# A change to a kernel

A Trainium2 kernel in raw Bass. Each change is traced through the code before it is run; then its result is given, and at the end why.

## The inputs

From the reference program:

~~~python
kernel_name = 'mk_hybrid_d1_jaxref_r8_d2a28d'
~~~

The reference program's inputs, by name, type and shape:

~~~text
L0_attn_a_x: float32 [32, 256, 128]
L0_attn_a_W_qkv: float32 [384, 128]
L0_attn_a_b_qkv: float32 [384]
L0_attn_a_W_out: float32 [128, 128]
L0_attn_a_b_out: float32 [128]
L0_attn_b_Wq: float32 [128, 128]
L0_attn_b_Wk: float32 [128, 128]
L0_attn_b_Wv: float32 [128, 128]
L0_attn_b_Wp: float32 [128, 128]
L0_attn_b_pos_emb_k: float32 [256, 8]
L0_ffn_gate_w: float32 [32, 128]
L0_ffn_gate_bias: float32 [32]
L0_ffn_w_gate: float32 [32, 64, 128]
L0_ffn_w_up: float32 [32, 64, 128]
L0_ffn_w_down: float32 [32, 128, 64]
L0_ffn_sh_gate: float32 [128, 128]
L0_ffn_sh_up: float32 [128, 128]
L0_ffn_sh_down: float32 [128, 128]
~~~

## The kernel

This version passes the check below. Parts that the changes do not touch are left out, as marked.

~~~python
import concourse.bass as bass
from concourse import mybir
from contextlib import ExitStack
BATCH, T, D = 32, 256, 128
P = 128
HALVES = T // P
H = 16
HD = D // H
TOPK = int(T * 0.3)
NE, NI = 32, 64
EB = NE * NI // P
NBLK = EB + 1
NG, GSZ = 8, NE // 8
REL = 128
# ... lines 15 to 17 left out
J = 8
# ... lines 19 to 27 left out
class Own:
    def __init__(self, eng, sem):
        self.eng, self.sem, self.n = eng, sem, 0
    def mark(self, ins):
        ins.then_inc(self.sem, 1)
        self.n += 1
        return self.n
    def need(self, n):
        self.eng.wait_ge(self.sem, n)
    def link(self, ins):
        self.need(self.mark(ins))
    def end(self):
# ... lines 40 to 42 left out
        self.eng.sem_clear(self.sem)
        self.n = 0
def build(nc, x, W_qkv, b_qkv, W_out, b_out, Wq, Wk, Wv, Wp, pos, gate_w, gate_bias,
# ... lines 46 to 50 left out
    AX = mybir.AxisListType.X
    ctx = ExitStack()
    with ctx:
        def sb(name, shape, dt=f32):
            return ctx.enter_context(nc.sbuf_tensor(name, shape, dt))
        def sem(name):
            return ctx.enter_context(nc.semaphore(name))
        bank = [ctx.enter_context(nc.psum_tensor(f"bank{i}", [P, 512], f32)) for i in range(8)]
        misc = bank[6:8]
        xres = sb("xres", [P, BATCH * HALVES, D])
# ... lines 61 to 68 left out
        bo = sb("bo", [P, D])
# ... lines 70 to 79 left out
        gbias = sb("gbias", [P, NE])
# ... lines 81 to 83 left out
        half_pow = sb("half_pow", [P, HALVES])
        eps_t = sb("eps_t", [P, HALVES])
        stats = sb("stats", [P, HALVES, 6])
        mv = sb("mv", [P, HALVES, 2])
        vareps = sb("vareps", [P, HALVES])
        rstd = sb("rstd", [P, HALVES])
        xn = sb("xn", [P, HALVES, D])
        xT = sb("xT", [P, T])
# ... lines 92 to 101 left out
        GT = 16
        NB4 = 4
        actx = ctx.enter_context(ExitStack())
        def ab(name, shape, dt=f32):
            return actx.enter_context(nc.sbuf_tensor(name, shape, dt))
        SS = ab("SS", [P, NB4, GT, T])
        spare = SS[:, 2:4, :, :].rearrange("p a t k -> p (a t k)")
        stage = spare[:, 0:3 * EB * P].rearrange("p (w k c) -> p w k c", w=3, k=EB)
        pext = spare[0:HD, 3 * EB * P:3 * EB * P + 2 * T + J]
        WGROUPS = 3 * EB // 4
        sctx = ctx.enter_context(ExitStack())
        def sb_setup(name, shape):
            return sctx.enter_context(nc.sbuf_tensor(name, shape, f32))
        nat = sb_setup("nat", [P, 11, P])
        gnat = sb_setup("gnat", [NE, D])
        pnat = sb_setup("pnat", [P, 2, HD])
        s_ones = sem("s_ones")
        s_const = sem("s_const")
# ... lines 120 to 125 stand in the diff
        s_trc = sem("s_trc")
        s_rep = sem("s_rep")
        s_pext = sem("s_pext")
        s_px = sem("s_px")
        s_setv = sem("s_setv")
        b_egd = b_qkv.rearrange("(w r e g d) -> w e g d r", w=3, r=2, e=2, g=4)
        x_dram = x.rearrange("b (h p) d -> p (b h) d", p=P)
        out_dram = out.rearrange("b (h p) d -> p (b h) d", p=P)
# ... lines 134 to 144 stand in the diff
                    for g in range(4):
                        row = PAD32 * g + PAD16 * e
                        sp.dma_start(bqs[row:row + HD, :, e], b_egd[0, e, g], allow_slow_non_contiguous=True).then_inc(s_w, 16)
# ... lines 148 to 162 stand in the diff
                    pool.memset(ident[:, :], 0.0), pool.memset(mask_h16[:, :], 1.0),
                    pool.memset(half_pow[:, :], -0.5), pool.memset(eps_t[:, :], EPS),
                ]
                one[-1].then_inc(s_ones, 1)
                pool.wait_ge(s_ones, 1)
                pool.affine_select(out=ident[:, :], in_=ident[:, :], compare_op=ALU.not_equal, fill=1.0, base=0,
                                   pattern=[[-1, P]], channel_multiplier=1)
                pool.affine_select(out=mask_h16[:, :], in_=mask_h16[:, :], compare_op=ALU.is_ge, fill=0.0, base=0,
                                   pattern=[[-HD, H]], channel_multiplier=1).then_inc(s_ones, 1)
                pool.wait_ge(s_ones, 2)
                pool.affine_select(out=mask_h16[:, :], in_=mask_h16[:, :], compare_op=ALU.is_ge, fill=0.0, base=HD - 1,
                                   pattern=[[HD, H]], channel_multiplier=-1).then_inc(s_const, 1)
# ... lines 175 to 181 stand in the diff
                        last.then_inc(s_tr, 1)
                nc.tensor.transpose(bank[5][:, 0:NE], gnat[:, :], ident[0:NE, 0:NE])
                for k in range(2):
                    last = nc.tensor.transpose(bank[4][0:HD, 64 + k * P:64 + (k + 1) * P], pnat[:, k, :], ident[:, :])
# ... lines 186 to 191 stand in the diff
            @block.vector
            def _(dve):
                own = Own(dve, sem("set_own"))
                nc.vector.memset(bqs[:, :, :], 0.0).then_inc(s_setv, 1)
                nc.vector.memset(wksT[:, :, :], 0.0)
                own.link(nc.vector.memset(wqsT[:, :, :], 0.0))
                NJ = 11
                def put(n, src):
# ... lines 200 to 219 left out
                mid = T - J + (J - 1) - REL
# ... lines 221 to 224 left out
                nc.vector.tensor_copy(pext[:, mid + 2 * REL:], pext[:, mid + 2 * REL - 1:mid + 2 * REL].to_broadcast([HD, tail])).then_inc(s_pext, 1)
# ... lines 226 to 230 left out
        def norm_dve(dve, own, b, s):
            rows = xres[:, bass.ds(b * HALVES, HALVES), :]
# ... lines 233 to 237 left out
            n.then_inc(s["mv"], 1)
            dve.wait_ge(s["rstd"], b + 1)
# ... lines 240 to 242 left out
            n.then_inc(s["xn"], 1)
        def norm_pool(pool, own, b, s):
            pool.wait_ge(s["mv"], b + 1)
            own.link(pool.tensor_tensor(vareps[:, :], mv[:, :, 1], eps_t[:, :], ALU.add))
            pool.tensor_tensor(rstd[:, :], vareps[:, :], half_pow[:, :], ALU.pow).then_inc(s["rstd"], 1)
            own.end()
        def sems(tag, names):
            return {n: sem(f"{tag}_{n}") for n in names.split()}
# ... lines 251 to 272 left out
        mxs = ab("mxs", [P, NB4, GT])
        acc = ab("acc", [P, 3, NB4, GT])
        nt = ab("nt", [P, 2, GT])
        tmp = ab("tmp", [P, GT])
        shift = ab("shift", [P, GT])
        hi_t = ab("hi_t", [P, 2, GT])
        kk = ab("kk", [P, 2, GT])
        osum = ab("osum", [P, 2, T])
        rinv8 = ab("rinv8", [P, HALVES, 8])
        zt = ab("zt", [P, 2, T])
# ... lines 283 to 293 stand in the diff
        ones128 = ab("ones128", [P, 1])
# ... lines 295 to 301 stand in the diff
        PT = bank[3:5]
        O = bank[5]
        o_all = O[:, 0:HALVES * H * VW].rearrange("p (n w) -> p n w", w=VW)
        def runs(t, lag=0, n=GROUPS):
            return not isinstance(t, int) or 0 <= t - lag < n
        def first(t, n):
            return isinstance(t, int) and t == n
        def wait(eng, sm, v):
            if not (isinstance(v, int) and v <= 0):
                eng.wait_ge(sm, v)
        M0, M1 = misc
        USES = ({"xT": -1, "q0": -1, "q1": -1, "k": -1, "qn": -1, "qtok": -1, "oT": 2, "mom": -1, "v": -1},
                {"n0": 2, "f0": 1, "ktok": -1, "gram": -1, "n1": 2, "f1": 1, "y": 2})
        def before(m, b, what):
            order = USES[m]
            first = sum(lag == -1 for lag in order.values())
# ... lines 318 to 335 left out
        def m0_before(b, what):
            return before(0, b, what)
# ... lines 338 to 347 left out
            with eng.Fori(*BODY) as i:
                for u in range(4):
                    step(i * 4 + u, i * 2 + u // 2, u)
            for i in (BODY[1], BODY[1] + 1):
                for u in range(4):
                    if 4 * i + u <= GROUPS + 3:
                        step(4 * i + u, 2 * i + u // 2, u)
        with nc.Block() as block:
# ... lines 356 to 365 stand in the diff
                                                half_p[:, :].rearrange("p (i h) -> p i h", i=HALVES), ALU.pow))
                    pool.tensor_scalar(kap[:, par, :, :], sig[:, par, :, :], 1.0 / (T ** 0.5 * T * DENS), None, ALU.mult)
                    own.link(pool.tensor_scalar(nt0[:, par, :, :], sig[:, par, :, :], -Z0 / T ** 0.5, None, ALU.mult))
                    pool.sem_inc(s["u0"], 2)
                def biased_rows(n):
                    wait(pool, s["m0c"], n + 1)
                    pool.sem_inc(s["pgate"], 1)
                    pool.tensor_tensor(qtok[:, :, :], qtok[:, :, :], bq[:, :].unsqueeze(1).to_broadcast([P, HALVES, D]), ALU.add).then_inc(s["qrows"], 1)
                front(0)
                pool.memset(half_p[:, :], 0.5)
                pool.memset(ones128[:, :], 1.0)
                pool.memset(mask_bd[:, :, :], 1.0).then_inc(s["ini"], 1)
                pool.wait_ge(s["ini"], 1)
                pool.affine_select(out=mask_bd[:, :, :], in_=mask_bd[:, :, :], compare_op=ALU.is_ge, fill=0.0, base=0,
                                   pattern=[[-HD, H], [0, HD]], channel_multiplier=1).then_inc(s["ini"], 1)
                pool.iota(iota[:, :, :], [[0, GT], [1, 15]], base=1, channel_multiplier=0,
                          allow_small_or_imprecise_dtypes=True)
                pool.wait_ge(s["ini"], 2)
                pool.affine_select(out=mask_bd[:, :, :], in_=mask_bd[:, :, :], compare_op=ALU.is_ge, fill=0.0, base=HD - 1,
                                   pattern=[[HD, H], [0, HD]], channel_multiplier=-1).then_inc(s["ini"], 1)
                biased_rows(5)
                guess(0, 0)
                own.end()
                def step(t, b, u):
                    par, even = u // 2 % 2, u % 2 == 0
                    bb = t // 2 if isinstance(t, int) else b
                    ahead = not isinstance(bb, int) or 0 <= bb < BATCH - 1
                    def move(k, done, prev, out):
                        wait(pool, s["signs"], signs(t, ("c1", "c2")[k]))
                        kp = kap[:, par, 8 * (u % 2):8 * (u % 2) + 8, :].rearrange("p h i -> p (h i)")
                        pool.sem_inc(s["pgate"], 1)
                        own.link(pool.tensor_scalar(shift[:, :], acc[:, k, u, :], float(T - 2 * TARGET), -0.5 * GAIN[k], ALU.add, ALU.mult))
                        own.link(pool.tensor_tensor(shift[:, :], shift[:, :], kp, ALU.mult))
                        pool.tensor_tensor(out, prev, shift[:, :], ALU.add).then_inc(s[done], 1)
                        pool.wait_ge(s[done], t + 1)
                    def xrow2(b):
                        if isinstance(b, int):
                            return xres[:, b * HALVES:(b + 1) * HALVES, :]
                        return xres[:, bass.ds(b * HALVES, HALVES), :]
                    def outsiders(lag, heads):
                        if not runs(t, lag):
                            return
                        for h in heads:
                            wait(pool, s["pused"], 8 * (t - lag) + h - 3)
                            pool.sem_inc(s["pgate"], 1)
                            for i in range(HALVES):
                                c = 2 * h + i
                                last = pool.tensor_scalar(gone[:, h % 4, i, :], SS[:, (u - lag) % 4, c, :], mid[:, (u - lag) % 4, 0, c:c + 1], 0.0,
                                                          ALU.subtract, ALU.min)
# ... lines 415 to 425 stand in the diff
                    if runs(t):
                        move(0, "u1", nt0[:, par, 8 * (u % 2):8 * (u % 2) + 8, :].rearrange("p h i -> p (h i)"), nt[:, 0, :])
                    if not even and ahead:
                        biased_rows(m0_before(bb, "qtok"))
                    if runs(t, 2):
                        wait(pool, s["okay"], t - 1)
                    outsiders(2, (0, 1))
# ... lines 433 to 435 left out
                    if not even and ahead:
                        guess(bb + 1, (par + 1) % 2)
                    outsiders(2, (4, 5))
                    if even and runs(bb, 0, BATCH):
                        wait(pool, s["m0c"], m0_before(bb - 1, "v") + 1)
                        wait(pool, s["pv"], 4 * (t - 2))
                        pool.sem_inc(s["pgate"], 1)
                        pool.tensor_tensor(vaug4[:, par, :, :, 0:HD],
                                           vraw[:, :, :].rearrange("p (t h) d -> p t h d", t=HALVES),
                                           bv[:, :].rearrange("p (h d) -> p h d", d=HD).unsqueeze(1).to_broadcast([P, HALVES, H, HD]),
                                           ALU.add).then_inc(s["vput"], 1)
                        wait(pool, s["xn"], bb + 1)
                        pool.sem_inc(s["pgate"], 1)
                        rows = xrow2(bb)
                        pool.tensor_tensor(rows, rows, bo[:, :].unsqueeze(1).to_broadcast([P, HALVES, D]), ALU.add).then_inc(s["biased"], 1)
                    if u == 3:
                        own.end()
# ... lines 453 to 458 stand in the diff
                    sp.dma_start(px[HD * n:HD * n + HD, :], pext[:, J - 1 - j:J - 1 - j + T + (A - 1) * J]).then_inc(s_px, 16)
                def step(t, b, u):
                    par = u // 2 % 2
                    if not runs(t):
                        return
                    wait(sp, s["evac"], GT * t + GT)
                    sp.sem_inc(s["spgate"], 1)
                    wait(sp, s["pused"], 8 * (t - 3))
                    sp.sem_inc(s["spgate"], 1)
                    sp.dma_start(max_rows, mxs[:, u, :]).then_inc(s["copied"], 16)
                    sp.dma_start(q4x[:, u, :, :], q4[:, par, 2 * (u % 2):2 * (u % 2) + 2, :]).then_inc(s["copied"], 16)
                    sp.dma_start(k4x[:, u, :], k4[:, par, u % 2, :]).then_inc(s["copied"], 16)
                    wait(sp, s["copied"], COPIED * (t + 1))
                    sp.sem_inc(s["spgate"], 1)
                    rows = max_rows.rearrange("q (e g i) -> e g i q", e=2, i=HALVES)
                    for e in range(2):
                        sp.dma_start(q4x[HD + PAD16 * e:P:PAD32, u, e, :].rearrange("g (i q) -> g i q", i=HALVES), rows[e],
                                     allow_slow_non_contiguous=True).then_inc(s["turned"], 16)
                    wait(sp, s["turned"], TURNED * (t + 1))
                    sp.sem_inc(s["spgate"], 1)
                schedule(sp, step)
            @block.tensor
            def _(pe):
                def use0(n):
                    wait(pe, s["m0c"], n)
                def use1(n):
                    wait(pe, s["m1c"], n)
                def turn_x(b, n):
                    pe.wait_ge(s["xn"], b + 1)
# ... lines 488 to 502 left out
                def queries(n):
                    use0(n)
                    nc.tensor.matmul(M0[:, 0:T], wqT_a[:, :], xT[:, :], start=True, stop=True).then_inc(s["m0"], 1)
# ... lines 506 to 529 left out
                wait(pe, s["m0c"], 5)
                k_rows(0)
                q_rows(5)
                pe.wait_ge(s["ini"], 3)
                moments(1)
                wait(pe, s["m1c"], 2)
                spreads(6)
                values(7)
                def rows(h):
                    return slice(PAD32 * (h % 4), PAD32 * (h % 4 + 1))
                def free_bank(t, h):
                    wait(pe, s["evac"], GT * t + (-2, 0)[h] if h < 2 else GT * t + 2 * h - 4)
# ... lines 542 to 554 left out
                def step(t, b, u):
                    even = u % 2 == 0
                    bb = t // 2 if isinstance(t, int) else b
                    front = not isinstance(bb, int) or 0 <= bb < BATCH - 1
                    def judged():
                        wait(pe, s["failed"], t - 1)
                        use1(m1_before(bb, "f0" if even else "f1"))
                        nc.tensor.matmul(M1[0:1, 0:GT + 1], ones128[:, :], fail[:, :], start=True, stop=True).then_inc(s["m1"], 1)
# ... lines 563 to 565 left out
                    def remove(h, k):
# ... lines 567 to 569 left out
                        if k == HALVES - 1:
                            last.then_inc(s["pused"], 1)
                    def weigh(g, v, h):
                        if not runs(g):
                            return
                        wait(pe, s["pt"], 8 * g + h + 2)
                        if h == 0:
                            wait(pe, s["oc"], g)
                            wait(pe, s["vput"], bb - 1 if even else bb)
# ... lines 579 to 583 left out
                        last.then_inc(s["pv"], 1)
                    def turn_weights(groups):
                        for n in groups:
                            pe.wait_ge(s_stage, 48)
                            wait(pe, s["wtc"], n - 1)
                            for k in range(4):
                                last = nc.tensor.transpose(PT[n % 2][:, k * P:(k + 1) * P], stage[:, n // 4, 4 * (n % 4) + k, :], ident[:, :])
                            last.then_inc(s["wt"], 1)
                    def turn_sums():
                        wait(pe, s["oc"], t - 3)
# ... lines 594 to 598 left out
                    def turn_o():
                        pe.wait_ge(s["on"], 2 * (bb - 1))
# ... lines 601 to 604 left out
                    def project_o():
                        wait(pe, s["m0c"], m0_before(bb, "oT") + 1)
# ... lines 607 to 611 left out
                    if first(t, 1):
                        pe.wait_ge(s["wtc"], WGROUPS)
                    for d in range(4):
# ... lines 615 to 624 left out
                        if d == 2 and front:
                            if even:
                                project(1, m0_before(bb, "q1"))
                            else:
                                wait(pe, s["m1c"], m1_before(bb, "gram") + 1)
                                spreads(m0_before(bb, "mom"))
                        if runs(g):
                            wait(pe, s["turned"], TURNED * (g + 1))
                            wait(pe, s["pt"], 8 * g + a)
# ... lines 634 to 662 left out
                        if d == 3:
                            if even and front:
                                wait(pe, s["m0c"], m0_before(bb, "k") + 1)
# ... lines 666 to 674 left out
            def _(act):
                own = Own(act, s["aown"])
                def take_x(n):
# ... lines 678 to 680 left out
                    nc.scalar.activation(xTc[:, :], xT[:, :], ACT.Identity, bias=xsum[:, 1:2]).then_inc(s["m0c"], 1)
                def take_q(m, b, par, n):
                    wait(act, s["m0"], n + 1)
                    wait(act, s["copied"], COPIED * 2 * (b - 1))
# ... lines 685 to 689 left out
                    last.then_inc(s["m0c"], 1)
                def take_v(b, n):
                    wait(act, s["m0"], n + 1)
                    wait(act, s["vput"], b)
                    nc.scalar.copy(vraw[:, :, :].rearrange("p n d -> p (n d)"), M0[:, 0:T]).then_inc(s["m0c"], 1)
                def take_qn(n):
                    wait(act, s["m0"], n + 1)
                    nc.scalar.activation(qnat[:, :], M0[:, 0:T], ACT.Identity, bias=bnat[:, 0:1]).then_inc(s["m0c"], 1)
                def take_k(n):
                    wait(act, s["m1"], n + 1)
                    nc.scalar.copy(ktok[:, :, :].rearrange("p i d -> p (i d)"), M1[:, 0:T]).then_inc(s["m1c"], 1)
                def take_qr(n):
                    wait(act, s["m0"], n + 1)
                    nc.scalar.copy(qtok[:, :, :].rearrange("p i d -> p (i d)"), M0[:, 0:T]).then_inc(s["m0c"], 1)
# ... lines 704 to 711 left out
                def exponentials(g, h):
                    if not runs(g):
                        return
                    wait(act, s["pused"], 8 * g + h + 1)
                    wait(act, s["pv"], 4 * g + h // 2 - 1)
                    nc.scalar.activation(pT[:, h % 4, :, :].rearrange("p t i -> p (t i)"), PT[h % 2][:, :], ACT.Exp,
                                         scale=SCALE_A).then_inc(s["pt"], 1)
                def step(t, b, u):
                    par, even = u // 2 % 2, u % 2 == 0
                    bb = t // 2 if isinstance(t, int) else b
                    front = not isinstance(bb, int) or 0 <= bb < BATCH - 1
                    def count(tt, k, uu, bias, ready, done, part=range(GT)):
                        if part[0] == 0:
                            wait(act, s[ready], tt + 1)
                        for c in part:
                            wait(act, s["signs"], signs(t, done, c) - 1)
                            nc.scalar.activation(junk[:, c % 2, :], SS[:, uu % 4, c, :], ACT.Sign, bias=bias(c),
                                                 accum_out=acc[:, k, uu % 4, c:c + 1]).then_inc(s["signs"], 1)
# ... lines 730 to 733 left out
                    for h in range(9):
# ... lines 735 to 738 left out
                        if h == 4 and runs(t, 2):
                            f1 = m1_before(bb, "f0" if even else "f1")
                            wait(act, s["m1"], f1 + 1)
                            nc.scalar.copy(flags[:, :], M1[0:1, 0:GT + 1]).then_inc(s["m1c"], 1)
                        if runs(t):
                            k, j = h // 3, h % 3
                            ready, done, bias = PASS[k]
                            if h == 0:
                                wait(act, s["evac"], GT * t + GT)
# ... lines 748 to 759 left out
                        if not even and h == 4 and runs(bb, 2, BATCH):
                            wait(act, s["m0"], m0_before(bb, "oT") + 1)
                            nc.scalar.copy(oT[:, :], M0[:, 0:T]).then_inc(s["m0c"], 1)
                        if not even and front and h == 8:
                            take_v(bb + 1, m0_before(bb, "v"))
                        if h == 8 and runs(t, 3):
                            wait(act, s["pv"], 4 * (t - 2))
                            nc.scalar.copy(osum[:, :, :].rearrange("p c i -> p (c i)"), O[:, :]).then_inc(s["oc"], 1)
# ... lines 768 to 771 left out
            def _(dve):
                own = Own(dve, s["own"])
                V = nc.vector
                def statistics(b):
                    for h in range(HALVES):
                        n = own.mark(V.bn_stats(stats[:, h, :], xrow(b, h)))
                    own.need(n)
                    for h in range(HALVES):
                        n = V.bn_aggr(mv[:, h, :], stats[:, h, :])
                    n.then_inc(s["mv"], 1)
                def xrow(b, h):
# ... lines 783 to 793 stand in the diff
                def take_mom(b, n):
                    wait(dve, s["m0"], n + 1)
                    dve.sem_inc(s["gate"], 1)
                    wait(dve, s["qrows"], b + 1)
                    V.tensor_tensor(prod[:, :, :].rearrange("p n d -> p (n d)"), M0[:, 0:T], qtok[:, :, :].rearrange("p i d -> p (i d)"),
                                    ALU.mult).then_inc(s["m0c"], 1)
                    wait(dve, s["m0c"], n + 1)
                    own.link(V.tensor_reduce(var[:, :], prod[:, :, :], AX, ALU.add))
# ... lines 802 to 808 stand in the diff
                own.link(V.memset(va[:, :, HD:VW], 1.0))
                dve.wait_ge(s["ini"], 3)
                take_g(1)
                take_mom(0, 6)
                own.end()
                def step(t, b, u):
                    par, even = u // 2 % 2, u % 2 == 0
                    bb = t // 2 if isinstance(t, int) else b
                    front = not isinstance(bb, int) or 0 <= bb < BATCH - 1
                    tail = runs(bb, 2, BATCH)
                    z1 = (u + 3) % 4
                    z2 = (u + 2) % 4
                    def evac(h):
                        if not runs(t, -1):
                            return
                        if h % HALF == 0 and runs(t, 3):
                            wait(dve, s["out"], 8 * (t - 3) + h + HALF)
                            dve.sem_inc(s["gate"], 1)
                        wait(dve, s["scores"], 8 * (t + 1) + h + 1)
                        for i in range(HALVES):
                            c = 2 * h + i
                            V.tensor_scalar(SS[:, (u + 1) % 4, c, :], S[h % 3][:, i * T:(i + 1) * T], 1.0, -3.0e38, ALU.mult, ALU.max,
                                            accum_out=mxs[:, (u + 1) % 4, c:c + 1]).then_inc(s["evac"], 1)
                    def largest(lag, p, between):
# ... lines 833 to 843 left out
                        for i in range(2):
                            own.need(n - 1 + i)
                            m = own.mark(V.max(L[:, y, 2 * p + i, 0:8], zt[:, i, :]))
                        next(between, None)
                        for i in range(2):
                            own.need(m - 1 + i)
                            n = own.mark(V.match_replace(zt[:, i, :], L[:, y, 2 * p + i, 0:8], zt[:, i, :], GONE))
                        next(between, None)
                        for i in range(2):
                            own.need(n - 1 + i)
                            m = own.mark(V.max(L[:, y, 2 * p + i, 8:16], zt[:, i, :]))
                        next(between, None)
                    def picks():
# ... lines 857 to 884 stand in the diff
                        sums = M1[:, :].rearrange("p (i h w) -> p i h w", i=HALVES, h=8)
                        own.link(V.reciprocal(rinv8[:, :, :], sums[:, :, :, HD]))
                        q = 8 * (u % 2)
                        V.tensor_tensor(onrm[:, :, :].rearrange("p i (h d) -> p i h d", d=HD)[:, :, q:q + 8, :], sums[:, :, :, 0:HD],
                                        rinv8[:, :, :].unsqueeze(3).to_broadcast([P, HALVES, 8, HD]), ALU.mult).then_inc(s["m1c"], 1)
                        wait(dve, s["m1c"], n1 + 1)
                        dve.sem_inc(s["on"], 1)
                    def checked():
                        if runs(t, 2):
                            check_flags()
                        yield
                    def check_flags():
                        n1 = m1_before(bb, "f0" if even else "f1")
                        wait(dve, s["m1c"], n1 + 1)
                        dve.sem_inc(s["gate"], 1)
                        redo(dve, V, z2)
                        dve.sem_inc(s["okay"], 1)
                    def take_weights(groups):
                        for n in groups:
                            dve.wait_ge(s["wt"], n + 1)
                            V.tensor_copy((wgT, wuT, wdT)[n // 4][:, 4 * (n % 4):4 * (n % 4 + 1), :].rearrange("p k c -> p (k c)"),
                                          PT[n % 2][:, :]).then_inc(s["wtc"], 1)
                    if first(t, 2):
                        dve.wait_ge(s_xr, 48)
                        dve.wait_ge(s_px, 16 * 2 * J)
                    if even and front:
                        statistics(bb + 1)
                    chosen = picks()
                    for h in range(8):
                        evac(h)
# ... lines 915 to 921 stand in the diff
                            next(chosen, None)
                        if h == 1 and runs(t, 1):
                            wait(dve, s["upper"], t)
                            dve.sem_inc(s["gate"], 1)
                        if h == 2 and runs(t, 4):
                            normalise()
                        if front and not even:
                            if h == 1:
                                take_g(m1_before(bb, "gram"))
                            if h == 5:
                                take_mom(bb + 1, m0_before(bb, "mom"))
                        if h == 7 and not even and tail:
# ... lines 934 to 949 stand in the diff
                def redo(dve, V, z):
                    slow = Own(dve, s["slow"])
                    any_failed = dve.value_load(flags[0:1, GT:GT + 1], min_val=0, max_val=P * GT)
                    with dve.If(any_failed > 0):
                        with dve.Fori(0, GT) as c:
                            failed = dve.value_load(flags[0:1, bass.ds(c, 1)], min_val=0, max_val=P)
                            with dve.If(failed > 0):
                                slow.n = 0
                                src = SS[:, z, bass.ds(c, 1), :].rearrange("p a t -> p (a t)")
                                w = work[:, :]
                                slow.link(V.tensor_copy(w, src))
# ... lines 961 to 969 left out
                                dve.sem_clear(s["slow"])
# ... lines 971 to 973 left out
        def xrow(b, h):
            if isinstance(b, int):
                return xres[:, b * HALVES + h, :]
            return xres[:, bass.ds(b * HALVES + h, 1), :].rearrange("p a d -> p (a d)")
        def wait(eng, sm, v):
            if not (isinstance(v, int) and v <= 0):
                eng.wait_ge(sm, v)
        def experts(tag):
# ... lines 982 to 1004 left out
            s = sems(tag, "mv rstd xn m mc gu th gm hid lg comb yused own pown gate shw cb0 cb1 cb2 cb3")
# ... lines 1006 to 1028 left out
            with nc.Block() as block:
                @block.gpsimd
                def _(pool):
                    own = Own(pool, s["pown"])
                    def deviation(b):
                        pool.wait_ge(s["mv"], b + 1)
                        own.link(pool.tensor_tensor(vareps[:, :], mv[:, :, 1], eps_t[:, :], ALU.add))
                        pool.tensor_tensor(rstd[:, :], vareps[:, :], half_pow[:, :], ALU.pow).then_inc(s["rstd"], 1)
                    deviation(0)
                    own.end()
                    def batch(b, par, more):
                        for e in range(EB):
# ... lines 1041 to 1044 left out
                            pool.tensor_tensor(hid[:, e % NBUF, :], g_m[:, e % NBUF, :],
                                               cbs[:, par, e, :], ALU.mult).then_inc(s["hid"], 1)
# ... lines 1047 to 1050 left out
                def _(sp):
                    for b in range(BATCH):
# ... lines 1053 to 1057 left out
                        for c in range(EB // CHUNK):
                            for two in range(2):
                                k = slice(c * CHUNK, (c + 1) * CHUNK)
                                sp.dma_start(cbs[two * NI:(two + 1) * NI, b % 2, k, :],
                                             shares[b % 2].rearrange("(o k two) t -> two o k t", o=1, two=2)[two, :, k, :]
                                             .to_broadcast([NI, CHUNK, T])).then_inc(s[f"cb{c}"], 16)
                    for c in range(EB // CHUNK):
                        sp.wait_ge(s[f"cb{c}"], LANDED * BATCH)
                @block.tensor
                def _(pe):
# ... lines 1068 to 1072 left out
                    def turn_x(b, n):
                        pe.wait_ge(s["xn"], b + 1)
# ... lines 1075 to 1106 left out
                    def batch(b, par, more):
                        nxt = 1 - par
# ... lines 1109 to 1161 left out
                def _(dve):
# ... lines 1163 to 1165 left out
                    def statistics(b):
                        dve.sem_inc(s["gate"], 1)
# ... lines 1168 to 1172 left out
                        n.then_inc(s["mv"], 1)
                    def normed(b):
                        dve.wait_ge(s["rstd"], b + 1)
                        for h in range(HALVES):
                            n = V.tensor_scalar(xn[:, h, :], xrow(b, h), mv[:, h, 0:1], rstd[:, h:h + 1], ALU.subtract, ALU.mult)
                        n.then_inc(s["xn"], 1)
                    def router(b, n_rt):
# ... lines 1180 to 1184 left out
                        def share(h):
                            return V.scalar_tensor_tensor(comb[:, h, :], comb[:, h, :], GONE_BELOW, sg[:, h, :], ALU.is_le, ALU.mult,
                                                          accum_out=wsum[:, h:h + 1])
# ... lines 1188 to 1217 left out
                    def done():
                        own.need(own.n)
                        dve.sem_inc(s["comb"], 1)
# ... lines 1221 to 1231 left out
                    def batch(b, par, more):
                        steps = router(b + 1, use(b, "rt")) if more else []
                        at = 0
                        for e in range(NBLK):
# ... lines 1236 to 1253 left out
                            V.tensor_tensor(g_m[:, e % NBUF if e < EB else NBUF, :], g_s[:, e % 3, :], g[:, T:2 * T], ALU.mult).then_inc(s["gm"], 1)
# ... lines 1255 to 1266 left out
                    dve.wait_ge(s["yused"], BATCH)
# ... lines 1268 to 1290 left out
        s = sems("b", "mv rstd xn m mc q1 scw qd qz scores nmax exp pused pt pv oc on ini own pown gate turned")
# ... lines 1292 to 1321 left out
        with nc.Block() as block:
            @block.gpsimd
            def _(pool):
                own = Own(pool, s["pown"])
                def deviation(b):
                    pool.wait_ge(s["mv"], b + 1)
                    own.link(pool.tensor_tensor(vareps[:, :], mv[:, :, 1], eps_t[:, :], ALU.add))
                    pool.tensor_tensor(rstd[:, :], vareps[:, :], half_pow[:, :], ALU.pow).then_inc(s["rstd"], 1)
                    own.end()
                def by_row(b, half):
# ... lines 1332 to 1335 left out
                    pool.tensor_tensor(q2[:, blocks, :, :], qrow[:, :, blocks].rearrange("p h a -> p a h").unsqueeze(3).to_broadcast([P, A // 2, HG, J]),
                                       mask_h8[:, :].unsqueeze(1).unsqueeze(1).to_broadcast([P, A // 2, HG, J]), ALU.mult).then_inc(s["qz"], 1)
# ... lines 1338 to 1348 left out
            def _(sp):
# ... lines 1350 to 1362 left out
                sp.wait_ge(s["qd"], LOADS * BATCH)
            @block.tensor
            def _(pe):
                def turn_x(b, n):
                    pe.wait_ge(s["xn"], b + 1)
# ... lines 1368 to 1380 left out
                def transposes(b, u):
                    pe.wait_ge(s["exp"], UNITS * b + u + 1)
                    wait(pe, s["pt"], UNITS * b + u - 1)
# ... lines 1384 to 1387 left out
                    last.then_inc(s["pused"], 1)
                def products(p, par):
                    pe.sem_inc(s["turned"], 1)
                    for i in range(2):
                        for kind in range(2):
                            for hg in range(2):
                                rows = slice(64 * hg, 64 * (hg + 1))
# ... lines 1395 to 1403 left out
                def weigh(b, par, g, k):
                    if k == 0:
                        pe.wait_ge(s["pt"], UNITS * b + 8 * g + 8)
                        wait(pe, s["oc"], 2 * b + g)
# ... lines 1408 to 1413 left out
                    if k == 2 * HH - 1:
                        last.then_inc(s["pv"], 1)
                def turn_sums(b, g, n):
                    pe.wait_ge(s["oc"], 2 * b + (g + 1))
# ... lines 1418 to 1421 left out
                def turn_o(b, n):
                    pe.wait_ge(s["on"], 2 * b + 2)
# ... lines 1424 to 1432 left out
                pe.wait_ge(s["ini"], 1)
# ... lines 1434 to 1485 left out
            def _(act):
# ... lines 1487 to 1501 left out
                def exponentials(b, u):
                    act.wait_ge(s["nmax"], UNITS * b + u + 1)
                    wait(act, s["pused"], UNITS * b + u - 3)
# ... lines 1505 to 1508 left out
                def copy_pt(b, u):
                    p, hg = u // 2, u % 2
                    g, r = p // PER, p % PER
                    act.wait_ge(s["pused"], UNITS * b + u + 1)
                    if r == 0 and hg == 0:
                        wait(act, s["pv"], 2 * b + (g - 1))
                    nc.scalar.copy(pTb[:, g, :, HG * hg:HG * (hg + 1), 4 * J * r:4 * J * (r + 1)],
                                   PT[u % 2][:, :].rearrange("p (t h r) -> p t h r", t=2, h=HG)).then_inc(s["pt"], 1)
# ... lines 1517 to 1550 left out
            def _(dve):
# ... lines 1552 to 1557 left out
                    dve.sem_inc(s["gate"], 1)
# ... lines 1559 to 1564 left out
                def normed(b):
                    dve.wait_ge(s["rstd"], b + 1)
                    for h in range(HALVES):
                        n = V.tensor_scalar(xn[:, h, :], xrow(b, h), mv[:, h, 0:1], rstd[:, h:h + 1], ALU.subtract, ALU.mult)
                    n.then_inc(s["xn"], 1)
# ... lines 1570 to 1582 left out
                    dve.sem_inc(s["on"], 1)
# ... lines 1584 to 1653 left out
~~~

## The check

Each version is built for the chip and then run in the instruction-level simulator with its race detector on. The run must end, and the outputs must be finite and agree with the reference within bounds. A version can fail by a data race, a semaphore race, a deadlock, NaN or inf, wrong values, a read of memory that it has not written, or a refusal by the build. The simulator fills memory that was never written with NaN and refuses most reads of bytes that still belong to an earlier tile.

## Change 1, to the kernel above

~~~diff
--- before.py
+++ after.py
@@ -120,6 +120,7 @@
         s_w = sem("s_w")
         s_x = sem("s_x")
         s_xr = sem("s_xr")
+        s_b = sem("s_b")
         s_stage = sem("s_stage")
         s_gw = sem("s_gw")
         s_tr = sem("s_tr")
@@ -134,11 +135,8 @@
         with nc.Block() as block:
             @block.sync
             def _(sp):
-                for i, w in enumerate((W_qkv[0:P, :], W_qkv[P:2 * P, :], W_qkv[2 * P:3 * P, :], W_out,
-                                       Wq, Wk, Wv, Wp, sh_gate, sh_up, sh_down)):
+                for i, w in enumerate((W_qkv[0:P, :], W_qkv[P:2 * P, :], W_qkv[2 * P:3 * P, :], W_out)):
                     sp.dma_start(nat[:, i, :], w).then_inc(s_w, 16)
-                sp.dma_start(gnat[:, :], gate_w).then_inc(s_w, 16)
-                sp.dma_start(pnat[:, :, :], pos.rearrange("(k p) d -> p k d", p=P)).then_inc(s_w, 16)
                 sp.dma_start(xres[:, 0:2 * HALVES, :], x_dram[:, 0:2 * HALVES, :]).then_inc(s_x, 16)
                 sp.wait_ge(s_setv, 1)
                 for e in range(2):
@@ -148,15 +146,6 @@
                 sp.dma_start(bnat[:, :], b_qkv[0:D].rearrange("(n a) -> n a", a=1), allow_slow_non_contiguous=True).then_inc(s_w, 16)
                 sp.dma_start(bq[:, :], b_qkv[0:D].rearrange("(a n) -> a n", a=1).to_broadcast([P, D])).then_inc(s_w, 16)
                 sp.dma_start(bv[:, :], b_qkv[2 * D:3 * D].rearrange("(a n) -> a n", a=1).to_broadcast([P, D])).then_inc(s_w, 16)
-                sp.dma_start(bo[:, :], b_out.rearrange("(a n) -> a n", a=1).to_broadcast([P, D])).then_inc(s_w, 16)
-                sp.dma_start(gbias[:, :], gate_bias.rearrange("(a n) -> a n", a=1).to_broadcast([P, NE])).then_inc(s_w, 16)
-                sp.dma_start(stage[:, 0], w_gate.rearrange("e i h -> (e i) h").rearrange("(k p) h -> p k h", p=P)).then_inc(s_stage, 16)
-                sp.dma_start(stage[:, 1], w_up.rearrange("e i h -> (e i) h").rearrange("(k p) h -> p k h", p=P)).then_inc(s_stage, 16)
-                sp.dma_start(stage[:, 2].rearrange("h k (e i) -> h (k e) i", e=2), w_down.rearrange("e h i -> h e i")).then_inc(s_stage, 16)
-                n = (BATCH - 2) * HALVES // 3
-                for c in range(3):
-                    k = slice(2 * HALVES + c * n, 2 * HALVES + (c + 1) * n)
-                    sp.dma_start(xres[:, k, :], x_dram[:, k, :]).then_inc(s_xr, 16)
             @block.gpsimd
             def _(pool):
                 one = [
@@ -175,7 +164,7 @@
             @block.tensor
             def _(pe):
                 pe.wait_ge(s_const, 1)
-                pe.wait_ge(s_w, 16 * 26)
+                pe.wait_ge(s_w, 16 * 24)
                 for n in range(11):
                     last = nc.tensor.transpose(bank[n // 4][:, (n % 4) * P:(n % 4 + 1) * P], nat[:, n, :], ident[:, :])
                     if n % 4 == 3 or n == 10:
@@ -186,6 +175,10 @@
                 last.then_inc(s_tr, 1)
             @block.scalar
             def _(act):
+                for i, w in enumerate((Wq, Wk, Wv, Wp, sh_gate, sh_up, sh_down)):
+                    nc.scalar.dma_start(nat[:, 4 + i, :], w).then_inc(s_w, 16)
+                nc.scalar.dma_start(gnat[:, :], gate_w).then_inc(s_w, 16)
+                nc.scalar.dma_start(pnat[:, :, :], pos.rearrange("(k p) d -> p k d", p=P)).then_inc(s_w, 16)
                 act.wait_ge(s_tr, 4)
                 nc.scalar.copy(gwT[:, :], bank[5][:, 0:NE]).then_inc(s_gw, 1)
                 act.wait_ge(s_gw, 1)
@@ -283,11 +276,10 @@
         vraw = ab("vraw", [P, HALVES * H, HD])
         L = ab("L", [P, 2, GT, 16])
         iota = ab("iota", [P, GT, 15])
-        oh = ab("oh", [P, GT, 15])
+        oh = ab("oh", [P, 2, GT, 15])
         pick = ab("pick", [P, 2, GT, 15])
         nxt = ab("nxt", [P, GT])
         mid = ab("mid", [P, NB4, 2, GT])
-        fine = ab("fine", [P, NB4, GT])
         fail = ab("fail", [P, GT + 1])
         flags = ab("flags", [1, GT + 1], mybir.dt.int32)
         junk = ab("junk", [P, 2, T], mybir.dt.bfloat16)
@@ -295,7 +287,7 @@
         half_p = ab("half_p", [P, HALVES * H])
         mask_bd = ab("mask_bd", [P, H, HD])
         s = sems("a", "mv rstd xn m0 m0c m1 m1c var sig scores evac signs u0 u1 u2 thr failed flag okay "
-                      "copied turned biased qrows spgate out pused pt pv on own aown pown slow oc gate pgate upper vput ini wt wtc")
+                      "copied turned biased qrows spgate out pused pt pv on own aown pown slow oc gate pgate upper vput ini wt wtc hot picked")
         max_rows = nc.dram_tensor("max_rows", (P, GT), f32, kind="Internal").ap()
         COPIED, TURNED = 48, 32
         S = bank[0:3]
@@ -356,10 +348,19 @@
             @block.gpsimd
             def _(pool):
                 own = Own(pool, s["pown"])
+                def xhalf(b, h):
+                    if isinstance(b, int):
+                        return xres[:, b * HALVES + h, :]
+                    return xres[:, bass.ds(b * HALVES + h, 1), :].rearrange("p a d -> p (a d)")
                 def front(b):
                     pool.wait_ge(s["mv"], b + 1)
                     own.link(pool.tensor_tensor(vareps[:, :], mv[:, :, 1], eps_t[:, :], ALU.add))
-                    pool.tensor_tensor(rstd[:, :], vareps[:, :], half_pow[:, :], ALU.pow).then_inc(s["rstd"], 1)
+                    own.link(pool.tensor_tensor(rstd[:, :], vareps[:, :], half_pow[:, :], ALU.pow))
+                    wait(pool, s["m0c"], 0 if isinstance(b, int) and b == 0 else m0_before(b - 1, "xT"))
+                    pool.sem_inc(s["pgate"], 1)
+                    for h in range(HALVES):
+                        n = pool.tensor_scalar(xn[:, h, :], xhalf(b, h), mv[:, h, 0:1], rstd[:, h:h + 1], ALU.subtract, ALU.mult)
+                    n.then_inc(s["xn"], 1)
                 def guess(b, par):
                     pool.wait_ge(s["var"], b + 1)
                     own.link(pool.tensor_tensor(sig[:, par, :, :].rearrange("p h i -> p i h"), var[:, :].rearrange("p (i h) -> p i h", i=HALVES),
@@ -415,11 +416,13 @@
                             last.then_inc(s["out"], 1)
                     if runs(t, 1):
                         wait(pool, s["signs"], signs(t - 1, "c3"))
-                        wait(pool, s["failed"], t - 2)
+                        wait(pool, s["picked"], t - 2)
                         pool.sem_inc(s["pgate"], 1)
                         own.mark(pool.tensor_scalar(hi_t[:, u % 2, :], nt[:, 1, :], -1.0, None, ALU.mult))
                         own.link(pool.tensor_scalar(kk[:, u % 2, :], acc[:, 2, (u + 3) % 4, :], -0.5, float(TOPK - T // 2), ALU.mult, ALU.add))
                         pool.sem_inc(s["upper"], 1)
+                        pool.tensor_tensor(oh[:, u % 2, :, :], iota[:, :, :], kk[:, u % 2, :].unsqueeze(2).to_broadcast([P, GT, 15]),
+                                           ALU.is_equal).then_inc(s["hot"], 1)
                     if even and ahead:
                         front(bb + 1)
                     outsiders(3, (6, 7))
@@ -453,6 +456,16 @@
                 schedule(pool, step)
             @block.sync
             def _(sp):
+                sp.dma_start(bo[:, :], b_out.rearrange("(a n) -> a n", a=1).to_broadcast([P, D])).then_inc(s_b, 16)
+                sp.dma_start(gbias[:, :], gate_bias.rearrange("(a n) -> a n", a=1).to_broadcast([P, NE])).then_inc(s_b, 16)
+                sp.dma_start(stage[:, 0], w_gate.rearrange("e i h -> (e i) h").rearrange("(k p) h -> p k h", p=P)).then_inc(s_stage, 16)
+                sp.dma_start(stage[:, 1], w_up.rearrange("e i h -> (e i) h").rearrange("(k p) h -> p k h", p=P)).then_inc(s_stage, 16)
+                sp.dma_start(stage[:, 2].rearrange("h k (e i) -> h (k e) i", e=2), w_down.rearrange("e h i -> h e i")).then_inc(s_stage, 16)
+                n = (BATCH - 2) * HALVES // 3
+                for c in range(3):
+                    k = slice(2 * HALVES + c * n, 2 * HALVES + (c + 1) * n)
+                    sp.dma_start(xres[:, k, :], x_dram[:, k, :]).then_inc(s_xr, 16)
+                sp.wait_ge(s_b, 32)
                 sp.wait_ge(s_pext, 1)
                 for n in range(2 * J):
                     j = n % J
@@ -783,11 +796,6 @@
                     if isinstance(b, int):
                         return xres[:, b * HALVES + h, :]
                     return xres[:, bass.ds(b * HALVES + h, 1), :].rearrange("p a d -> p (a d)")
-                def normed(b):
-                    dve.wait_ge(s["rstd"], b + 1)
-                    for h in range(HALVES):
-                        n = V.tensor_scalar(xn[:, h, :], xrow(b, h), mv[:, h, 0:1], rstd[:, h:h + 1], ALU.subtract, ALU.mult)
-                    n.then_inc(s["xn"], 1)
                 def take_g(n):
                     wait(dve, s["m1"], n + 1)
                     V.tensor_tensor(gram[:, :], M1[:, 0:P], mask_bd[:, :, :].rearrange("p h d -> p (h d)"), ALU.mult).then_inc(s["m1c"], 1)
@@ -802,7 +810,6 @@
                     V.tensor_scalar(var[:, :], var[:, :], 0.0, None, ALU.max).then_inc(s["var"], 1)
                 dve.wait_ge(s_x, 16)
                 statistics(0)
-                normed(0)
                 own.link(V.tensor_scalar(steep[:, :], ident[:, :], STEEP, None, ALU.mult))
                 va = vaug4[:, :, :, :, :].rearrange("p a t h w -> p (a t h) w")
                 own.link(V.memset(va, 0.0))
@@ -857,28 +864,23 @@
                         if not runs(t, 2):
                             return
                         y = (u + 1) % 2
-                        hot = own.mark(V.tensor_tensor(oh[:, :, :], iota[:, :, :], kk[:, y, :].unsqueeze(2).to_broadcast([P, GT, 15]), ALU.is_equal))
-                        yield
-                        own.need(own.n)
-                        first = own.mark(V.tensor_tensor(pick[:, 0, :, :], oh[:, :, :], L[:, y, :, 0:15], ALU.mult))
-                        second = own.mark(V.tensor_tensor(pick[:, 1, :, :], oh[:, :, :], L[:, y, :, 1:16], ALU.mult))
-                        above = own.mark(V.tensor_tensor(fine[:, z2, :], L[:, y, :, 0], hi_t[:, y, :], ALU.is_lt))
+                        wait(dve, s["hot"], t - 1)
+                        if own.n:
+                            own.need(own.n)
+                        first = own.mark(V.tensor_tensor(pick[:, 0, :, :], oh[:, y, :, :], L[:, y, :, 0:15], ALU.mult))
+                        second = own.mark(V.tensor_tensor(pick[:, 1, :, :], oh[:, y, :, :], L[:, y, :, 1:16], ALU.mult))
+                        level = own.mark(V.tensor_tensor(tmp[:, :], L[:, y, :, 0], hi_t[:, y, :], ALU.is_ge))
                         yield
                         own.need(second)
-                        both = own.mark(V.tensor_reduce(mid[:, z2, :, :].rearrange("p a t -> p (a t)"),
-                                                        pick[:, :, :, :].rearrange("p a t j -> p (a t) j"), AX, ALU.add))
+                        V.tensor_reduce(mid[:, z2, :, :].rearrange("p a t -> p (a t)"),
+                                        pick[:, :, :, :].rearrange("p a t j -> p (a t) j"), AX, ALU.add).then_inc(s["picked"], 1)
                         yield
-                        own.need(both)
-                        apart = own.mark(V.tensor_tensor(nxt[:, :], mid[:, z2, 1, :], mid[:, z2, 0, :], ALU.is_lt))
+                        wait(dve, s["picked"], t - 1)
+                        dve.sem_inc(s["gate"], 1)
+                        apart = own.mark(V.scalar_tensor_tensor(nxt[:, :], mid[:, z2, 1, :], 1.0e-6, mid[:, z2, 0, :], ALU.max, ALU.is_ge))
                         yield
                         own.need(apart)
-                        positive = own.mark(V.scalar_tensor_tensor(tmp[:, :], mid[:, z2, 0, :], 1.0e-6, nxt[:, :], ALU.is_gt, ALU.mult))
-                        yield
-                        own.need(positive)
-                        both = own.mark(V.tensor_tensor(fine[:, z2, :], fine[:, z2, :], tmp[:, :], ALU.mult))
-                        yield
-                        own.need(both)
-                        V.tensor_scalar(fail[:, 0:GT], fine[:, z2, :], 0.0, 0.0, ALU.is_equal, ALU.add, accum_out=fail[:, GT:GT + 1]).then_inc(s["failed"], 1)
+                        V.scalar_tensor_tensor(fail[:, 0:GT], nxt[:, :], 0.0, tmp[:, :], ALU.add, ALU.max, accum_out=fail[:, GT:GT + 1]).then_inc(s["failed"], 1)
                     def normalise():
                         n1 = m1_before(bb, "n0" if even else "n1")
                         wait(dve, s["m1"], n1 + 1)
@@ -915,7 +917,6 @@
                         if first(t, 0):
                             take_weights(range(WGROUPS * h // 8, WGROUPS * (h + 1) // 8))
                         if h == 0:
-                            next(chosen, None)
                             largest(2, 7, iter(()))
                             next(chosen, None)
                         if h == 1:
@@ -934,16 +935,13 @@
                             wait(dve, s["m1"], m1_before(bb, "y") + 1)
                             dve.sem_inc(s["gate"], 1)
                             wait(dve, s["biased"], bb - 1)
-                            for i in range(HALVES):
-                                n = V.tensor_tensor(xrow(bb - 2, i), xrow(bb - 2, i), M1[:, i * P:(i + 1) * P], ALU.add)
-                            n.then_inc(s["m1c"], 1)
+                            rows = xres[:, (bb - 2) * HALVES:(bb - 1) * HALVES, :] if isinstance(bb, int) else xres[:, bass.ds((bb - 2) * HALVES, HALVES), :]
+                            V.tensor_tensor(rows, rows, M1[:, 0:T].rearrange("p (i d) -> p i d", i=HALVES), ALU.add).then_inc(s["m1c"], 1)
                         if h >= 1:
                             largest(1, h - 1, chosen if h <= 2 else checked() if h == 4 else iter(()))
                         if h == 2:
                             for _ in chosen:
                                 pass
-                        if h == 1 and even and front:
-                            normed(bb + 1)
                     if u == 3:
                         dve.sem_inc(s["gate"], 1)
                         own.end()
~~~

### Trace

1. Hunks in order.
- A new semaphore `s_b` is added.
- Setup sync queue keeps nat 0..3, x, bqs, bnat, bq and bv. It loses nat 4..10, gnat, pnat, bo, gbias, stage and the xres remainder.
- PE waits for `16 * 24`.
- The scalar queue loads nat 4..10, gnat and pnat.
- `oh` gets two slots and `fine` goes. `hot` and `picked` are added.
- Pool `front` also writes `xn`. Pool writes `oh`, and waits on `picked` instead of `failed`.
- The main-block sync queue loads bo, gbias, stage and xres, then waits `s_b` 32.
- DVE loses `normed`. `picks` is shortened, and the residual add becomes one instruction.

2. Does 24 match? Sync issues 4 + 8 (two e, four g) + 3 = 15, and scalar issues 7 + 2 = 9. That is 24 DMAs, or 384. PE waits for the full total, so no partial count from two queues can satisfy it. The seven scalar tiles go to nat 4..10 and the list keeps its old order. Closed by `pe.wait_ge(s_w, 16 * 24)`.

3. Stage in the main block: it takes 3·16·128 = 6144 elements of `spare`, covering SS slot 2 (4096) and half of slot 3. PE reads it after `s_stage` 48. DVE evacuates into slot 2 at t=1. It first needs scores for group 2, and DVE at t=0 has already waited `s["wt"]` up to WGROUPS in `take_weights`, so the stage reads are over. pext is at 6144..6663, in slot 3, which is first written at t=2 after `dve.wait_ge(s_px, 16 * 2 * J)`. Both overlays stay ordered.

4. xres for batches 2 and up: `statistics(2)` runs at t=2 after DVE waits `s_xr` 48. Pool `front(2)` then waits `mv` 3, which follows that wait. The new Pool read of xres is ordered.

5. Can DVE overwrite `mv` while Pool still reads it for `xn`? DVE statistics(bb+1) follows take_mom(bb), at t-1, or `take_mom(0, 6)` for bb=0. take_mom needs M0, which PE derives after its `xn` wait. The last Pool `tensor_scalar` raises `xn`, so the reads are done. `rstd` is read by Pool only after `own.link`.

6. Can Pool overwrite `xn` under PE? front(b) waits for m0c up to the entry before batch b's xT. That count contains the previous xT's consumption by ACT, which follows the PE transposes. For a cycle, Pool at even t needs ACT's take_v of batch bb, at t-1; that needs `vput` bb, reached at Pool's preceding even step. Its V product is PE work of earlier steps. The printed lines show no cycle, though parts of PE and ACT are left out.

7. `oh`, `hi_t`: Pool at t writes slot u%2, last read by DVE at t-1. DVE's reduce at t-1 raises `picked` to t-2, and Pool waits for t-2. At t=3 it waits for 1, raised by DVE t=2. DVE at t waits hot t-1, raised by Pool at t-1: t=2 needs 1 and Pool t=1 gives 1. The `level` read of hi_t is issued before the reduce on the strict FIFO VectorE queue. `iota` is written by Pool before its third `ini` increment; DVE waits `ini` 3 before var, and Pool's guess waits var, so it has landed.

8. `picks` values: old fail is not(L0<hi and mid1<mid0 and mid0>1e-6). New `tmp` is L0>=hi; new `nxt` is max(mid1,1e-6)>=mid0; their max is the same predicate. Whether the accumulator sums or takes a maximum, `any_failed > 0` agrees. Reuse of `tmp` and `nxt` in the next step follows check_flags at h=4, whose m1c wait comes after PE's wait on `failed`. `if own.n` is satisfied at h=0 once `largest(2, 7, …)` has marked its writes. The first half of `picks` thus reads a complete L.

9. Residual add: one SBUF tensor of [P,2,128] and M1[:,0:256] viewed alike, with only one PSUM input. Shapes and increment count match the last increment of the old pair.

10. bo and gbias lose the PE wait on `s_w` 26, which with the end of the setup block covered them. gbias has no printed reader in this block, so it is left to a later one, after sync has waited 32. bo is read here: at even t with `runs(bb, 0, BATCH)`, Pool executes `pool.tensor_tensor(rows, rows, bo[:, :]…)`. The first trip is t=0, bb=0.

11. Who orders that read after bo lands? The only wait on `s_b` is `sp.wait_ge(s_b, 32)`, on the sync sequencer. Pool's printed waits at t=0 are signs c1, m0c, pv at 4·(-2) (skipped), xn 1, and pused or okay with lag (skipped).
- signs c1 comes from ACT after `evac` 16, and evac from DVE after PE scores.
- m0c comes from PE, ACT and DVE.
- None descends from sync's `s_b` wait: `copied` in take_q is COPIED·2·(b-1), zero for b=1. PE's `turned` waits guard later lagged groups. sync itself waits evac 16 before issuing those DMAs.

12. Could `s_stage` or `s_px` supply the order? Stage is issued after bo on the same queue, but the Trainium skill's DMA page says completion is not FIFO per issuing engine: a later DMA's full count covers bo only if it uses all of bo's SDMA engines, and whether a chain leads from `s_stage` to Pool before the add is not traced here. PE also waits `s_stage` for the weights in step 0. `s_px`, which does follow the `s_b` wait, is first observed by DVE at t=2, two steps too late. Pool lines 433 to 435 are left out; nothing printed there supplies the edge.

13. Timing: bo is the block's first DMA and needs about 2 µs, while Pool reaches the add after the sign passes. Values would therefore likely be right, and the suspected fault is an unordered pair: DMA write of bo against Pool read. A detector that follows semaphore edges would report such a pair.

14. Forecast: counts, slots, predicates and the new Pool normalisation hold. The one suspected gap is the bo read at t=0, so a data race is expected first. The doubt is an edge in unseen lines or a detector that treats the early completion as enough.

Verdict before the run: it fails with a data race (chance of passing: 36 in 100).

### Result

The version was refused by the build.

~~~text
AssertionError: tensor_tensor on nc.gpsimd: is_equal with in0 dt.float32, in1 dt.float32 and out dt.float32 has no Pool-engine datapath: with a floating-point out the Pool engine runs only pow, or add, subtract and mult on floating-point inputs (neuron-cc: NCC_IBIR766 "the Pool engine only supports pow/add/subtract/mult for float TensorTensor", or NCC_IXCG966 / NCC_IXCG083 when in0 is a 32- or 64-bit integer); use nc.vector.tensor_tensor
  line 348, in build: @block.gpsimd
  line 456, in _: schedule(pool, step)
  line 339, in schedule: step(u, 0, u)
  line 424, in step: pool.tensor_tensor(oh[:, u % 2, :, :], iota[:, :, :], kk[:, u % 2, :].unsqueeze(2).to_broadcast([P, GT, 15]),
~~~

## Trying a fix

The build refuses `pool.tensor_tensor(oh[:, u % 2, :, :], ...)` with `ALU.is_equal` at line 424: with a float32 out, Pool runs only pow, or add, subtract and mult on floating-point inputs. Change 1 set this off by moving the one-hot comparison from VectorE to Pool. The trace checked its ordering, not the operation. `kk` varies along GT, so the comparison needs a tensor subtraction, then a test of the difference against constant 0.0, with a wait between. That keeps the work on Pool, where `tensor_scalar` already runs `min` outside the listed arithmetic. The other printed Pool `tensor_tensor` calls use allowed operations. In steps 10 and 11 Pool reads `bo` but only sync waits for `s_b`. The patch gives Pool that wait before its first step.

~~~diff
--- before.py
+++ after.py
@@ -386,4 +386,5 @@
                                    pattern=[[HD, H], [0, HD]], channel_multiplier=-1).then_inc(s["ini"], 1)
                 biased_rows(5)
+                pool.wait_ge(s_b, 32)
                 guess(0, 0)
                 own.end()
@@ -422,6 +423,7 @@
                         own.link(pool.tensor_scalar(kk[:, u % 2, :], acc[:, 2, (u + 3) % 4, :], -0.5, float(TOPK - T // 2), ALU.mult, ALU.add))
                         pool.sem_inc(s["upper"], 1)
-                        pool.tensor_tensor(oh[:, u % 2, :, :], iota[:, :, :], kk[:, u % 2, :].unsqueeze(2).to_broadcast([P, GT, 15]),
-                                           ALU.is_equal).then_inc(s["hot"], 1)
+                        own.link(pool.tensor_tensor(oh[:, u % 2, :, :], iota[:, :, :], kk[:, u % 2, :].unsqueeze(2).to_broadcast([P, GT, 15]),
+                                                    ALU.subtract))
+                        pool.tensor_scalar(oh[:, u % 2, :, :], oh[:, u % 2, :, :], 0.0, None, ALU.is_equal).then_inc(s["hot"], 1)
                     if even and ahead:
                         front(bb + 1)
~~~

Small integers and halves subtract exactly, so zero marks the same elements as before. `own.link` orders the two writes, the `picked` wait already guards the slot, and `hot` still rises once per step. The `s_b` wait depends on two unconditional DMAs and cannot close a cycle; it orders `bo` before every Pool step. The main risk is that Pool also refuses `is_equal` in `tensor_scalar`; a smaller one is a cycle or race in unseen lines around Pool's new normalisation. Chance of passing: 72 in 100.

The patched version passed the check.

The pass shows that Pool accepts `is_equal` in `tensor_scalar` and that no second fault shows; it was not run on a chip. The patch cures the fault for the check and keeps the one-hot work on Pool, at the price of one more instruction and one more wait in each step that makes it, besides the single wait on `s_b`. No run tested the `s_b` wait alone. The text before the patch puts it "before its first step", but it is meant only for the `bo` read; the add at even t is another place, and `guess(0, 0)` need not follow it.

## Why change 1 failed

The deciding rule is the message's: Pool's `tensor_tensor` with a floating-point output has no comparison, while `tensor_scalar` is a different instruction form, in which the passing build accepts `is_equal`. Before the change the comparison was a `V.tensor_tensor` on VectorE. A second rule covers `bo`: a reader on another engine needs a chain of waits from the full count of the DMA, or of a later DMA of the same queue that uses all its SDMA engines. Until the change PE's wait on `s_w` and the end of the setup block supplied it.

On a chip. The build refuses this version, so no program exists and nothing reaches a chip.

The trace in hindsight. Step 7 is where the fault was missed. It followed the slots, `hot` and `picked` for `oh`, but took for granted that the comparison stayed legal on Pool. The printed Pool code gave reason to ask: every other printed `tensor_tensor` there uses `ALU.add`, `ALU.mult` or `ALU.pow`. That pattern raises the question but does not prove the rule.

Step 14 therefore ranked a race first, although a refusal leaves nothing to race. The race suspected in steps 10 to 13 was never run: the build stopped first, and the patched version already has the wait. In the failing version `s_b` is observed only by sync, while Pool reads `bo` at t=0. The list of Pool's waits in step 11 leaves out `mv` 2, for which `front(1)` waits at t=0; DVE raises it in `statistics(1)`, and no printed wait before it descends from `s_b`. The recount of step 2 holds: 15 + 9 = 24 DMAs.

To carry over. When an elementwise instruction moves from VectorE to Pool, check its ALU operation, instruction form and dtypes against what Pool accepts before tracing its semaphores; here a float32 `tensor_tensor` with `is_equal` was refused.
